# A change to a kernel

A Trainium2 kernel in raw Bass. Each change is traced through the code before it is run; then its result is given, and at the end why.

## The inputs

From the reference program:

~~~python
kernel_name = 'mk_xattn_ffn_d2_seqx_r8_5f6793'
~~~

The reference program's inputs, by name, type and shape:

~~~text
x: float32 [2, 256, 512]
ctx_4096: float32 [2, 512, 512]
mask_BxSxS2_ff0: float32 [2, 256, 512]
L0_xattn_x1_scale: float32 [1]
L0_xattn_x1_zp: float32 [1]
L0_xattn_x2_scale: float32 [1]
L0_xattn_x2_zp: float32 [1]
L0_ffn_w_gate: float32 [1376, 512]
L0_ffn_w_up: float32 [1376, 512]
L0_ffn_w_down: float32 [512, 1376]
L1_xattn_wq: float32 [512, 4096]
L1_xattn_wk: float32 [512, 1024]
L1_xattn_wv: float32 [512, 1024]
L1_xattn_wo: float32 [4096, 512]
L1_ffn_gate_w: float32 [1376, 512]
L1_ffn_up_w: float32 [1376, 512]
L1_ffn_down_w: float32 [512, 1376]
L1_ffn_gate_scale: float32 []
L1_ffn_up_scale: float32 []
L1_ffn_down_scale: float32 []
~~~

## The kernel

This version passes the check below. Parts that the changes do not touch are left out, as marked.

~~~python
from contextlib import ExitStack
import numpy as np
import concourse.bass as bass
from concourse import mybir
ALU = mybir.AluOpType
ACT = mybir.ActivationFunctionType
AX = mybir.AxisListType
F32 = mybir.dt.float32
F32R = mybir.dt.float32r
BF16 = mybir.dt.bfloat16
FP8 = mybir.dt.float8e4
U32 = mybir.dt.uint32
U16 = mybir.dt.uint16
I32 = mybir.dt.int32
P = 128
BATCH, SEQ, D, CTX = 2, 256, 512, 512
TOK = BATCH * SEQ
NT = TOK // P
KD = D // P
CTOK = BATCH * CTX
NCT = CTOK // P
NH, NKV, DH = 32, 8, 128
# ... lines 23 to 26 left out
NMX = 3 * NI
MXT = 4
NFULL = NMX // MXT
NCH = NFULL + 1
CH = MXT * D
# ... lines 32 to 49 stand in the diff
LIFT = 2.0 ** 22
FLOOR = 1.5 * 2.0 ** 20
HALF = 2 * D
NSLOT = 4
# ... lines 54 to 61 left out
        self.sem, self.n = sem, 0
# ... lines 63 to 65 left out
def after(eng, sem, value):
    if isinstance(value, int) and value <= 0:
        return
    eng.wait_ge(sem, value)
# ... lines 70 to 73 left out
def build(nc, x, ctx_rows, ctx_cols, mask, scalars, ident, rope_k, rope_q, mxw, mxw_last,
          wk, wv, wq, wo, gate_w, up_w, down_w, k_scr, v_scr, out):
    with ExitStack() as ctx:
        def sem(name):
            return ctx.enter_context(nc.semaphore(name))
        def sb(name, shape, dt, scope=ctx):
            return scope.enter_context(nc.sbuf_tensor(name, shape, dt))
        ps = ctx.enter_context(nc.psum_tensor("ps", [P, 8 * 512], F32))
        psb = ps[:].bitcast(BF16)
        def bank(n, cols=512):
            return ps[:, n * 512:n * 512 + cols]
        def query_bank(head):
            return bank(7 if isinstance(head, int) and head == 1 else 6)
# ... lines 87 to 90 left out
        X = sb("X", [P, NT, D], F32)
        ropeK = sb("ropeK", [P, 2, CTX], F32)
# ... lines 93 to 96 left out
        sc = sb("sc", [P, 8], F32)
# ... lines 98 to 103 left out
        with ExitStack() as a:
            ctxT = sb("ctxT", [P, KD, CTOK], F32, a)
            wk_sb = sb("wk_sb", [P, 2, KD, DH], F32, a)
            k_st = sb("k_st", [P, NSLOT, CTX], F32, a)
            wv_sb = sb("wv_sb", [P, KD, NKV * DH], F32, a)
            v_st = sb("v_st", [P, NSLOT, 512], F32, a)
# ... lines 110 to 124 left out
            with ExitStack() as b:
                ctx_f = sb("ctx_f", [P, NCT, D], F32, b)
                q2 = sb("q2", [P, NCT, D], BF16, b)
            with ExitStack() as b:
                sb("skip_ctx_f", [P, NCT, D], F32, b)
                k_swp = sb("k_swp", [P, 2, CTX], F32, b)
            with ExitStack() as b:
                silu0 = sb("silu0", [P, 2, 512], F32, b)
                int0 = sb("int0", [P, IPAD], F32, b)
                f6 = sb("f6", [P, NT * D], FP8, b)
                f6c = sb("f6c", [P, NT * D], BF16, b)
                int_q = sb("int_q", [P, 2, IPAD], BF16, b)
                int_T = sb("int_T", [P, 2, IPAD], BF16, b)
        with ExitStack() as a:
            wo_sb = sb("wo_sb", [P, 2, 2, 2, D], F32R, a)
            ffn_raw = sb("ffn_raw", [P, 2, 3, D], F32, a)
            mask_sb = sb("mask_sb", [P, NT, CTX], F32, a)
            xt = sb("xt", [P, 2, KD, TOK], F32R, a)
            kr = sb("kr", [P, 2, CTX], F32, a)
            kr_swp = sb("kr_swp", [P, 2, CTX], F32, a)
            vr = sb("vr", [P, 2, 4, DH], F32, a)
            kt = sb("kt", [P, 2, 2, CTX], F32R, a)
# ... lines 147 to 155 left out
            prob = sb("prob", [P, NTILE, CTX], F32, a)
# ... lines 157 to 160 left out
        with ExitStack() as a:
            sb("skip_raw_mask", [P, 8 * D + 6 * D + NT * CTX], F32, a)
            xt_again = sb("xt_again", [P, 2, KD, TOK], F32R, a)
            fw = sb("fw", [P, 2, 3, 2, D], F32R, a)
            silu1 = sb("silu1", [P, 2, 512], F32, a)
# ... lines 166 to 172 stand in the diff
        wk_in = [sem(f"wk_in{i}") for i in range(2)]
        mx_in = [sem(f"mx_in{i}") for i in range(NRAW)]
# ... lines 175 to 179 left out
        q1_ready, q2_ready = sem("q1_ready"), sem("q2_ready")
# ... lines 181 to 188 left out
        mx_ready, mx_turned, mx_kept = sem("mx_ready"), sem("mx_turned"), sem("mx_kept")
        k_sums, k_cosed, k_swapped = sem("k_sums"), sem("k_cosed"), sem("k_swapped")
        k_sined, k_roped, k_copied = sem("k_sined"), sem("k_roped"), sem("k_copied")
        key_cosed, key_sined, key_roped = sem("key_cosed"), sem("key_sined"), sem("key_roped")
        k_stored = [sem(f"k_stored{i}") for i in range(NSLOT)]
        v_sums, v_copied = sem("v_sums"), sem("v_copied")
        v_stored = [sem(f"v_stored{i}") for i in range(NSLOT)]
        f6_step, f6_clipped = sem("f6_step"), sem("f6_clipped")
        gu_sums, silu_ready, inter_ready = sem("gu_sums"), sem("silu_ready"), sem("inter_ready")
        intq_ready, intq_turned, intT_ready = sem("intq_ready"), sem("intq_turned"), sem("intT_ready")
# ... lines 199 to 218 left out
        g1_sums, u1_sums, silu1_ready, int1_ready = sem("g1_sums"), sem("u1_sums"), sem("silu1_ready"), sem("int1_ready")
        int1h_ready, int1_split = sem("int1h_ready"), sem("int1_split")
# ... lines 221 to 240 stand in the diff
                return keys_out(i, j)
            if kind == "v":
# ... lines 243 to 248 left out
        def _(sp):
            def mx_load(i):
                after(sp, mx_free, 2 * (i - NRAW + 1))
                if i == NFULL:
                    sp.dma_start(mx_raw[:, i % NRAW, 0:D], mxw_last).then_inc(mx_in[i % NRAW], 16)
                else:
                    sp.dma_start(mx_raw[:, i % NRAW], mxw[i]).then_inc(mx_in[i % NRAW], 16)
            def k_load(i):
                after(sp, k_sums, 2 * (i - 1))
# ... lines 258 to 264 stand in the diff
                sp.wait_ge(v_copied, seq + 1)
                sp.dma_start(v_scr[4 * n:4 * n + 4, :, i].rearrange("g p c -> p g c"),
                             v_st[:, seq % NSLOT].rearrange("p (g c) -> p g c", g=4)).then_inc(v_stored[seq % NSLOT], 16)
            def stores(units):
                for kind, i, j in units:
                    if kind == "k":
                        key_store(i, j)
                    else:
                        value_store(i, j)
            def ctxT_load(b):
                sp.dma_start(ctxT[:, :, b * CTX:(b + 1) * CTX], ctx_cols[:, b * CTX:(b + 1) * CTX].rearrange("(k p) c -> p k c", p=P)).then_inc(ctxT_in[b], 16)
# ... lines 276 to 304 stand in the diff
            for slot in range(NSLOT):
                sp.wait_ge(k_stored[slot], 16 * ((11 - slot + NSLOT - 1) // NSLOT))
                sp.wait_ge(v_stored[slot], 16 * 2 * NCT // NSLOT)
            def wq_load(h, par):
                if within(h, NH):
                    after(sp, wq_split, h - 1)
                    sp.dma_start(wq_raw[:, par], wq[bass.ds(h, 1)].rearrange("o p k c -> (o p) k c")).then_inc(wq_in[par], 16)
# ... lines 312 to 315 left out
            def keys_load(g, b):
                if within(g, NKV):
                    after(sp, k_split, 2 * (g - 1) + b + 1)
                    rows = k_scr[bass.ds(g, 1), b].rearrange("o p c -> (o p) c")
                    sp.dma_start(kr[:, b], rows).then_inc(kr_in[b], 16)
                    if not first_keys(g):
                        sp.dma_start(kr_swp[0:64, b], rows[64:128]).then_inc(kr_in[b], 16)
                        sp.dma_start(kr_swp[64:128, b], rows[0:64]).then_inc(kr_in[b], 16)
            def values_load(g, b):
                if within(g, NKV):
                    after(sp, v_split, 2 * (g - 1) + b + 1)
                    sp.dma_start(vr[:, b], v_scr[bass.ds(g, 1), :, 4 * b:4 * b + 4].rearrange("o p t c -> (o p) t c")).then_inc(vr_in[b], 16)
            def unit(U, u, g):
# ... lines 329 to 348 left out
            for i, b in LATE_KEYS[:4]:
                key_store(i, b)
            sp.wait_ge(ffn0_done, NT)
            for U in range(4):
                unit(U, U, 0)
                if U == 0:
                    key_store(*LATE_KEYS[4])
            for slot in range(NSLOT):
                sp.wait_ge(k_stored[slot], 16 * 2 * NKV // NSLOT)
            with sp.Fori(1, NKV - 1) as g:
                for u in range(4):
                    unit(4 * g + u, u, g)
            for U in range(NUNIT - 4, NUNIT):
                unit(U, U % 4, NKV - 1)
# ... lines 363 to 380 left out
        def _(pe):
            mm = nc.tensor.matmul
            def take(unit):
                n = place[unit]
                if n >= len(ROTATE):
                    pe.wait_ge(*drained(rotation[n - len(ROTATE)]))
                return rotating(unit)
            def turn_quantised(turn):
                for h in range(2):
                    n = take(("q", turn, h))
                    for k in range(2):
                        for t in range(NT):
                            last = nc.tensor.transpose(bank16(n, HALF)[:, k * TOK + t * P:k * TOK + (t + 1) * P],
                                                       q1[:, t, (2 * h + k) * P:(2 * h + k + 1) * P], idb[:])
                    last.then_inc(q1_turned, 1)
            def attention0(b):
                pe.wait_ge(q2_ready, b + 1)
                n = take(("l", b, 0))
                for k in range(KD):
                    last = mm(bank(n), ones[:], q2[:, 4 * b + k], start=(k == 0), stop=(k == KD - 1))
                last.then_inc(l0_sums, 1)
                for t in range(2):
                    n = take(("l", b, t + 1))
                    for k in range(KD):
                        last = mm(bank(n), q1T[:, k, (2 * b + t) * P:(2 * b + t + 1) * P], q2[:, 4 * b + k], start=(k == 0), stop=(k == KD - 1))
                    last.then_inc(l0_sums, 1)
            def mx_turn(i, h):
                pe.wait_ge(mx_ready, i + 1)
                after(pe, mx_kept, 2 * i + h)
                for t in range(1 if i == NFULL else 2):
                    for k in range(KD):
                        lo = t * D + k * P
                        last = nc.tensor.transpose(bank16(0, HALF)[:, lo:lo + P],
                                                   mx_w[:, i % 2, h * HALF + lo:h * HALF + lo + P], idb[:])
                last.then_inc(mx_turned, 1)
            def key_part(i, b, n, parts):
                for k in parts:
                    last = mm(bank(n), wk_sb[:, i % 2, k], ctxT[:, k, b * CTX:(b + 1) * CTX], start=(k == 0), stop=(k == KD - 1))
# ... lines 419 to 425 left out
            def values(i, h, n):
# ... lines 427 to 430 left out
                for k in range(KD):
                    last = mm(bank(n), ctxT[:, k, i * P:(i + 1) * P], wv_sb[:, k, h * 512:(h + 1) * 512], start=(k == 0), stop=(k == KD - 1))
# ... lines 433 to 440 left out
            keys(0, 0, 0)
            for i in range(NFULL):
# ... lines 443 to 449 stand in the diff
                if i > 0:
                    mx_turn(i - 1, 1)
                if i == Q_AT:
                    pe.wait_ge(q1_ready, NT)
                    turn_quantised(0)
                if i == L0_AT - 1:
                    pe.wait_ge(q1T_ready, 2)
# ... lines 457 to 464 stand in the diff
            slices = [(0, 4), (4, 8), (8, 11)]
            def gate_up(t):
                for c, (lo, hi) in enumerate(slices):
# ... lines 468 to 470 left out
                    for m in range(2):
                        for k in range(KD):
                            last = mm(bank(4 + 2 * (n % 2) + m, w).rearrange("p (t c) -> p t c", c=P), q1T[:, k, t * P:(t + 1) * P],
# ... lines 474 to 494 left out
            def down(t):
                pe.wait_ge(intT_ready, t + 1)
                if t == 1:
                    pe.wait_ge(*keys_out(*LATE_KEYS[0]))
                after(pe, ffn0_done, t - 1)
                for c in range(NI):
# ... lines 501 to 508 stand in the diff
            late_keys(0, range(2, 4))
            pe.wait_ge(mx_kept, 2 * NFULL + 1)
# ... lines 511 to 522 left out
            def turn_rows(turn, banks):
                for t in range(NT):
# ... lines 525 to 527 left out
                    for k in range(KD):
                        last = nc.tensor.transpose(bank(banks[k])[:, t * P:(t + 1) * P], xhat[:, t, k * P:(k + 1) * P], idf[:])
# ... lines 530 to 536 left out
            def score(U, u, j, g):
# ... lines 538 to 545 left out
                if isinstance(U, int) and n == 1:
                    pe.wait_ge(*keys_out(*LATE_KEYS[3]))
# ... lines 548 to 550 left out
            def turn_probs(U, u, j):
# ... lines 552 to 557 left out
                if isinstance(V, int) and n < 2:
                    pe.wait_ge(*keys_out(*LATE_KEYS[2 + 2 * n]))
# ... lines 560 to 576 left out
            def query(U, u, j):
# ... lines 578 to 585 left out
                for n in range(4 * j - 4, 4 * j):
                    k, l, r = steps[n]
                    if isinstance(H, int) and H == 0 and n == 0:
                        pe.wait_ge(*keys_out(*LATE_KEYS[1]))
# ... lines 590 to 611 left out
            def unit(U, u, g):
# ... lines 613 to 632 left out
            def gate_up1(c, p):
                pe.wait_ge(fw_split, 2 * c + 1)
                after(pe, int1_ready, c - 1)
                for m, done in ((0, g1_sums), (1, u1_sums)):
                    for k in range(KD):
                        if isinstance(c, int) and c == 0 and m == 0:
                            pe.wait_ge(xtl_ready, KD + k + 1)
                        last = three(bank(2 * m + p), [fw[:, p, m, s, k * P:(k + 1) * P] for s in range(2)],
                                     [xt_again[:, s, k] for s in range(2)], k == 0, k == KD - 1)
                    last.then_inc(done, 1)
            def down1(c, p):
                pe.wait_ge(fw_split, 2 * c + 2)
                pe.wait_ge(int1_split, c + 1)
                for t in range(NT):
                    last = three(bank(4 + t), [int1s[:, p, s, t * P:(t + 1) * P] for s in range(2)],
# ... lines 648 to 661 left out
        def _(act):
            copy = nc.scalar.copy
            def keep_quantised(turn):
                for h in range(2):
                    act.wait_ge(q1_turned, 2 * turn + h + 1)
                    copy(q1T[:, 2 * h:2 * h + 2].rearrange("p k c -> p (k c)"), bank16(rotating(("q", turn, h)), HALF)).then_inc(q1T_ready, 1)
# ... lines 668 to 673 stand in the diff
                slot = (2 * i + b) % NSLOT
                after(act, k_stored[slot], 16 * (i // 2))
# ... lines 676 to 684 stand in the diff
                slot = seq % NSLOT
                after(act, v_stored[slot], 16 * (seq // NSLOT))
                copy(v_st[:, slot], bank(rotating(("v", i, h)))).then_inc(v_copied, 1)
            def mx_keep(i, h):
                n = 1 if i == NFULL else 2
                act.wait_ge(mx_turned, 2 * i + h + 1)
                copy(WT[:, MXT * i + 2 * h:MXT * i + 2 * h + n].rearrange("p t c -> p (t c)"), bank16(0, n * D)).then_inc(mx_kept, 1)
            def mx_lift(i, h):
                n = D if i == NFULL else HALF
# ... lines 694 to 697 left out
            def rows_scale():
                rows = xhat[:].rearrange("p t d -> p (t d)")
                act.wait_ge(ln_ready, NT)
                act.wait_ge(scal_step, 8)
                nc.scalar.activation(rows, rows, ACT.Identity, bias=sc[:, 1:2], scale=sx[:, 0:1]).then_inc(q1_scaled, 1)
                act.wait_ge(q1_scaled, 1)
                nc.scalar.activation(rows, rows, ACT.Identity, bias=sx[:, 6:7]).then_inc(q1_rounded, 1)
            def rows_keep():
                act.wait_ge(q1_clipped, 1)
                for t in range(NT):
# ... lines 708 to 720 stand in the diff
                kind, i, j = unit
                if kind == "k":
                    copy_keys(i, j)
# ... lines 724 to 746 stand in the diff
                copy_unit(STEPS[i][1][0])
# ... lines 748 to 760 stand in the diff
                    n = 3 * t + c
                    act.wait_ge(gu_sums, n + 1)
                    after(act, inter_ready, n - 1)
                    nc.scalar.activation(silu0[:, n % 2, 0:w], bank(4 + 2 * (n % 2), w), ACT.Silu).then_inc(silu_ready, 1)
            def keep_inter(t):
                act.wait_ge(intq_turned, t + 1)
                after(act, down_sums, t - 1)
                copy(int_T[:, t % 2], bank16(0, IPAD)).then_inc(intT_ready, 1)
            silu(0)
            mx_keep(NFULL - 1, 0)
            mx_keep(NFULL - 1, 1)
            silu(1)
            mx_keep(NFULL, 0)
            copy_keys(*LATE_KEYS[0])
# ... lines 775 to 778 left out
            copy_keys(*LATE_KEYS[1])
            keep_inter(NT - 1)
            copy_keys(*LATE_KEYS[2])
            def rows_high(turn, dst):
                for k in range(KD):
                    act.wait_ge(xh_turned, 4 * turn + k + 1)
                    copy(dst[:, 0, k], bank(ROW_BANKS[turn][k])).then_inc(xth_ready, 1)
            act.wait_ge(kr_in[0], 16)
            copy(kt[:, 0, 0], kr[:, 0]).then_inc(kh_ready, 1)
            act.wait_ge(kr_in[1], 16)
            copy(kt[:, 0, 1], kr[:, 1]).then_inc(kh_ready, 1)
            nc.scalar.activation(rsum[:, 0:1], sc[:, 0:1], ACT.Exp, scale=0.0)
            rows_high(0, xt)
            copy_keys(*LATE_KEYS[3])
# ... lines 793 to 801 left out
            def probs_high(U, u, j):
# ... lines 803 to 809 left out
                copy(pT[:, v % 2, 0, :, i * P:(i + 1) * P], bank(2 + i % 2).rearrange("p (k c) -> p k c", k=4)).then_inc(ph_ready, 1)
            def unit(U, u, g):
                for j in range(4):
                    if j == 0 and within(U + 2, NH):
# ... lines 814 to 817 left out
                        copy(q_swp[64:128], query_bank(H)[0:64]).then_inc(q_swapped, 1)
                        if isinstance(U, int) and U == 0:
                            copy_keys(*LATE_KEYS[4])
                    if j == 3 and within(U - 2, NUNIT):
# ... lines 822 to 824 left out
                        copy(oT[:, u % 2, 0], bank(4 + u % 2)).then_inc(oh_ready, 1)
                    probs_high(U, u, j)
                    exponent(U, u, j)
                    if j == 2 and within(U + 2, NH):
# ... lines 829 to 831 left out
                        copy(qt[:, par // 2, par % 2, 0], q_cos[:]).then_inc(qh_ready, 1)
                    if j == 1 and u == 3 and not first_keys(g + 1) and within(g + 1, NKV):
                        act.wait_ge(key_roped, 2 * g + 1)
                        after(act, scores, 4 * U)
                        copy(kt[:, 0, 0], kr[:, 0]).then_inc(kh_ready, 1)
                    if j == 1 and u == 0 and not first_keys(g) and within(g, NKV):
                        act.wait_ge(key_roped, 2 * g)
                        after(act, scores, 4 * U)
                        copy(kt[:, 0, 1], kr[:, 1]).then_inc(kh_ready, 1)
                    if j == 3 and u < 2 and within(g, NKV):
                        act.wait_ge(vr_in[u], 16 * (g + 1))
                        after(act, pv_sums, U - 1)
                        copy(vt[:, 0, u], vr[:, u]).then_inc(vh_ready, 1)
            for U in range(-3, 4):
                unit(U, U % 4, U // 4)
            with act.Fori(1, NKV - 1) as g:
                for u in range(4):
                    unit(4 * g + u, u, g)
            for U in range(NUNIT - 4, NUNIT + 3):
                unit(U, U % 4, U // 4)
            def silu_slice(c, p):
                act.wait_ge(g1_sums, c + 1)
                after(act, int1_ready, c - 1)
                nc.scalar.activation(silu1[:, p], bank(p), ACT.Silu, scale=sc[:, 4:5]).then_inc(silu1_ready, 1)
            def inter_high(c, p):
                act.wait_ge(int1_ready, c + 1)
                after(act, u1_sums, c + 1)
                copy(int1s[:, p, 0], int1[:, p]).then_inc(int1h_ready, 1)
# ... lines 860 to 868 left out
        def _(pool):
            tt = nc.gpsimd.tensor_tensor
# ... lines 871 to 873 left out
            def width(i):
                return D if i == NFULL else CH
            def scale_in(i):
                pool.wait_ge(mx_scale, i + 1)
                n, p = width(i), i % NRAW
                tt(blocks(mx_raw[:, p, 0:n]), blocks(mx_raw[:, p, 0:n]), over(mx_r[:, p, 0:n // BLK], n // BLK), ALU.mult).then_inc(mx_scaled, 1)
            def scale_out(i):
                pool.wait_ge(mx_rounded, i + 1)
                after(pool, mx_turned, 2 * (i - 1))
                n, p, e = width(i), i % 2, i % NRAW
                tt(blocks(mx_w[:, p, 0:n]), blocks(mx_q[:, p, 0:n]), over(mx_e[:, e, 0:n // BLK], n // BLK), ALU.mult).then_inc(mx_ready, 1)
# ... lines 885 to 905 stand in the diff
                fp6_out(int_q[:, t % 2], IPAD, t + 1, intq_ready)
            def split(high, low, raw, h_done, l_done, count):
                pool.sem_inc(pool_past_wait, 1)
                nc.gpsimd.tensor_scalar(high, raw, 1.0, 1.0, ALU.mult, ALU.mult).then_inc(h_done, 1)
                pool.wait_ge(h_done, count)
                tt(low, raw, high.bitcast(F32), ALU.subtract).then_inc(l_done, 1)
            def unit(U, u, g):
                for j in range(4):
                    V, v, i = (U, u, j - 1) if j else (U - 1, (u - 1) % 4, 3)
                    if within(V, NUNIT):
                        pool.wait_ge(inverse, 4 * V + i + 1)
                        pool.sem_inc(pool_past_wait, 1)
                        nc.gpsimd.tensor_scalar(prob[:, i], prob[:, i], rinv[:, i:i + 1], 1.0, ALU.mult, ALU.mult).then_inc(probs, 1)
                    if j == 0 and within(U + 2, NH):
                        pool.wait_ge(q_swapped, U + 3)
                        tt(q_swp[:].rearrange("p (b c) -> p b c", b=BATCH), q_swp[:].rearrange("p (b c) -> p b c", b=BATCH),
                           ropeQ[:, 1].unsqueeze(1).to_broadcast([P, BATCH, SEQ]), ALU.mult).then_inc(q_sined, 1)
# ... lines 923 to 928 left out
                    if j == 3 and u in (1, 2) and within(g + 1, NKV) and not first_keys(g + 1):
                        b = u - 1
                        pool.wait_ge(kr_in[b], 48 * g + 64)
                        tt(kr[:, b], kr[:, b], ropeK[:, 0], ALU.mult).then_inc(key_cosed, 1)
                        tt(kr_swp[:, b], kr_swp[:, b], ropeK[:, 1], ALU.mult).then_inc(key_sined, 1)
                    if j == 2 and within(U - 1, NH):
# ... lines 935 to 937 left out
                        if isinstance(H, int) and H == 0:
                            pool.wait_ge(k_sums, 2 * NKV)
# ... lines 940 to 952 left out
            def split_gate_up(c, p, turn):
# ... lines 954 to 956 left out
                for m in range(2):
                    nc.gpsimd.tensor_scalar(fw[:, p, m, 0], ffn_raw[:, p, m], 1.0, 1.0, ALU.mult, ALU.mult).then_inc(fwh_ready, 1)
                pool.wait_ge(fwh_ready, 3 * c + 2)
                tt(fw[:, p, 0:2, 1], ffn_raw[:, p, 0:2], fw[:, p, 0:2, 0].bitcast(F32), ALU.subtract).then_inc(fw_split, 1)
            def split_down(c, p):
                after(pool, d1_sums, NT * (c - 1))
                pool.sem_inc(pool_past_wait, 1)
                nc.gpsimd.tensor_scalar(fw[:, p, 2, 0], ffn_raw[:, p, 2], 1.0, 1.0, ALU.mult, ALU.mult).then_inc(fwh_ready, 1)
                pool.wait_ge(fwh_ready, 3 * c + 3)
                tt(fw[:, p, 2, 1], ffn_raw[:, p, 2], fw[:, p, 2, 0].bitcast(F32), ALU.subtract).then_inc(fw_split, 1)
# ... lines 967 to 979 left out
        def _(dve):
            tt, ts, stt = nc.vector.tensor_tensor, nc.vector.tensor_scalar, nc.vector.scalar_tensor_tensor
# ... lines 982 to 987 left out
            def row_stats(t):
                ln.mark(nc.vector.bn_stats(stats[:, t], X[:, t]))
# ... lines 990 to 996 left out
            def standardise(lo, hi):
                dve.wait_ge(ln_step, ln.n)
                var, r, step = var_eps[:, lo:hi], rstd[:, lo:hi], newton[:, lo:hi]
                chain(ln, ts(var, meanvar[:, lo:hi, 1], 1e-5, None, ALU.add))
                chain(ln, ts(r.bitcast(I32), var.bitcast(I32), -0.5, float(0x5F3759DF), ALU.mult, ALU.add))
                for _ in range(3):
                    chain(ln, stt(step, r, -0.5, r, ALU.mult, ALU.mult))
                    chain(ln, tt(step, step, var, ALU.mult))
                    chain(ln, stt(r, step, 1.5, r, ALU.add, ALU.mult))
                for t in range(lo, hi):
                    ts(xhat[:, t], X[:, t], meanvar[:, t, 0:1], rstd[:, t:t + 1], ALU.subtract, ALU.mult).then_inc(ln_ready, 1)
            def layernorm():
                for t in range(NT):
                    row_stats(t)
                normalise(0, NT)
# ... lines 1012 to 1019 stand in the diff
                scal.mark(ts(sx[:, 2:3], sc[:, 1:2], -1.0, 128.0, ALU.mult, ALU.add))
                chain(scal, ts(sx[:, 3:4], sc[:, 3:4], -1.0, 128.0, ALU.mult, ALU.add))
                scal.mark(tt(sx[:, 4:5], sc[:, 0:1], sc[:, 2:3], ALU.mult))
# ... lines 1023 to 1028 stand in the diff
            def clip_context(b):
                dve.wait_ge(q2_rounded, b + 1)
                rows_b = rows(ctx_f[:, 4 * b:4 * b + 4])
                ts(rows_b, rows_b, ROUND, ROUND + 255.0, ALU.max, ALU.min).then_inc(q2_clipped, 1)
            def sum_rows():
                dve.wait_ge(q1_ready, NT)
                chain(quant, ts(rs1[:, 1], rs1[:, 0], sx[:, 3:4], None, ALU.mult))
            def attention0(b):
                dve.wait_ge(l0_sums, 3 * b + 1)
                ts(col[:], bank(rotating(("l", b, 0))), sx[:, 5:6], sx[:, 2:3], ALU.add, ALU.mult).then_inc(l0_read, 1)
                dve.wait_ge(l0_read, 3 * b + 1)
                for t in range(2):
                    dve.wait_ge(l0_sums, 3 * b + t + 2)
                    stt(xhat[:, 2 * b + t], bank(rotating(("l", b, t + 1))), rs1[:, 1, 2 * b + t:2 * b + t + 1], col[:], ALU.add, ALU.add).then_inc(l0_read, 1)
                dve.wait_ge(l0_read, 3 * b + 3)
                for t in range(2 * b, 2 * b + 2):
                    stt(X[:, t], xhat[:, t], sx[:, 4:5], X[:, t], ALU.mult, ALU.add).then_inc(l0_done, 1)
            def width(i):
                return D if i == NFULL else CH
            def mx_peaks(i):
                p, n = i % NRAW, width(i)
                dve.wait_ge(mx_in[p], 16 * (i // NRAW + 1))
                nc.vector.tensor_reduce(mx_amax[:, 0:n // BLK], blocks(mx_raw[:, p, 0:n]), AX.X, ALU.max, apply_absolute_value=True).then_inc(mxa_step, 1)
            def mx_exponents(i):
# ... lines 1053 to 1057 left out
                ts(mx_r[:, p, 0:m].bitcast(I32), mx_e[:, p, 0:m].bitcast(I32), -1.0, -(2.0 ** 24), ALU.mult, ALU.add).then_inc(mx_scale, 1)
            def mx_round(i, h):
                p, n = i % 2, D if i == NFULL else HALF
                v = mx_raw[:, i % NRAW, h * HALF:h * HALF + n]
                lo = LIFT_BANK[h] * 1024
                lifted = psb[:, lo:lo + 2 * n].rearrange("p (n h) -> p n h", h=2)[:, :, 1]
                dve.wait_ge(mx_lifted, 2 * i + h + 1)
                stt(v, lifted, FLOOR, v, ALU.max, ALU.add).then_inc(mx_added, 1)
                dve.wait_ge(mx_added, 2 * i + h + 1)
                after(dve, mx_ready, i - 1)
                stt(mx_q[:, p, h * HALF:h * HALF + n], lifted, FLOOR, v, ALU.max, ALU.subtract).then_inc(mx_free, 1)
            def mx_clip(i):
# ... lines 1070 to 1085 stand in the diff
                chain(f6s, ts(f6_amax[:, 0:m], f6_amax[:, 0:m], 2.0 ** -100, None, ALU.max))
                chain(f6s, ts(f6_amax[:, 0:m].bitcast(U32), f6_amax[:, 0:m].bitcast(U32), EXP_MASK, None, ALU.bitwise_and))
                chain(f6s, ts(f6_r[:, 0:m].bitcast(I32), f6_amax[:, 0:m].bitcast(I32), -1.0, float(0x7F000000), ALU.mult, ALU.add))
                chain(f6s, ts(f6_r[:, 0:m], f6_r[:, 0:m], 2.0 ** -4, None, ALU.mult))
                chain(f6s, tt(blocks(f6[:, 0:n]), blocks(src), over(f6_r[:, 0:m], m), ALU.mult, saturate=False))
            def fp6_clip(n, earlier):
                m = n // BLK
                for s, count in earlier:
# ... lines 1094 to 1111 stand in the diff
                    clip_rows()
                if i == 2:
                    sum_rows()
# ... lines 1115 to 1134 stand in the diff
                for c, (lo, hi) in enumerate(bounds):
                    n = 3 * t + c
                    dve.wait_ge(silu_ready, n + 1)
                    tt(int0[:, lo:hi], silu0[:, n % 2, 0:hi - lo], bank(5 + 2 * (n % 2), hi - lo), ALU.mult).then_inc(inter_ready, 1)
            def inter_quantise(t):
                dve.wait_ge(inter_ready, 3 * t + 3)
                fp6(int0[:], IPAD)
                fp6_clip(IPAD, [(q1_ready, NT + 1), (intq_ready, t)])
            def add_down(t):
                dve.wait_ge(down_sums, t + 1)
                tt(X[:, t], bank(2 + t % 2), X[:, t], ALU.add).then_inc(ffn0_done, 1)
# ... lines 1146 to 1162 left out
            def rows_low(turn, dst):
                for k in range(KD):
                    dve.wait_ge(xth_ready, 4 * turn + k + 1)
                    tt(dst[:, 1, k], bank(ROW_BANKS[turn][k]), dst[:, 0, k].bitcast(F32), ALU.subtract).then_inc(xtl_ready, 1)
            rows_low(0, xt)
            for b in range(BATCH):
                dve.wait_ge(kh_ready, b + 1)
                tt(kt[:, 1, b], kr[:, b], kt[:, 0, b].bitcast(F32), ALU.subtract).then_inc(k_split, 1)
            dve.wait_ge(mask_in, 16)
            def unit(U, u, g):
                for j in range(4):
                    if j % 2 == 1 and within(U - 3, NUNIT):
# ... lines 1175 to 1177 left out
                        tt(X[:, tile], project_bank(V, i), X[:, tile], ALU.add).then_inc(proj_added, 1)
# ... lines 1179 to 1182 left out
                    if j == 3 and within(U - 2, NUNIT):
                        dve.wait_ge(oh_ready, U - 1)
                        tt(oT[:, u % 2, 1], bank(4 + u % 2), oT[:, u % 2, 0].bitcast(F32), ALU.subtract).then_inc(o_split, 1)
# ... lines 1186 to 1201 left out
                    if j == 0 and within(U + 2, NH):
# ... lines 1203 to 1207 left out
                        tt(q_cos[:].rearrange("p (b c) -> p b c", b=BATCH), query_bank(H).rearrange("p (b c) -> p b c", b=BATCH),
                           ropeQ[:, 0].unsqueeze(1).to_broadcast([P, BATCH, SEQ]), ALU.mult).then_inc(q_cosed, 1)
# ... lines 1210 to 1214 left out
                    if j == 1 and within(U + 2, NH):
                        dve.wait_ge(q_sined, U + 3)
                        dve.wait_ge(q_cosed, U + 3)
                        tt(q_cos[:], q_cos[:], q_swp[:], ALU.add).then_inc(q_roped, 1)
                    if j == 2 and within(U + 2, NH):
                        par = (u + 2) % 4
                        dve.wait_ge(qh_ready, U + 3)
                        tt(qt[:, par // 2, par % 2, 1], q_cos[:], qt[:, par // 2, par % 2, 0].bitcast(F32), ALU.subtract).then_inc(q_split, 1)
                    if j == 2 and u in (3, 0) and not first_keys(g + 1 if u == 3 else g) and within(g + 1 if u == 3 else g, NKV):
                        b = 0 if u == 3 else 1
                        dve.wait_ge(kh_ready, 2 * (g + 1) + 1 if u == 3 else 2 * g + 2)
                        tt(kt[:, 1, b], kr[:, b], kt[:, 0, b].bitcast(F32), ALU.subtract).then_inc(k_split, 1)
                    if (u, j) in ((2, 2), (3, 0)) and within(g + 1, NKV) and not first_keys(g + 1):
# ... lines 1228 to 1230 left out
                        tt(kr[:, b], kr[:, b], kr_swp[:, b], ALU.add).then_inc(key_roped, 1)
                    if j == 0 and u in (1, 2) and within(g, NKV):
                        b = u - 1
                        dve.wait_ge(vh_ready, 2 * g + b + 1)
                        tt(vt[:, 1, b], vr[:, b], vt[:, 0, b].bitcast(F32), ALU.subtract).then_inc(v_split, 1)
# ... lines 1236 to 1242 left out
            def inter1(c, p):
                dve.wait_ge(silu1_ready, c + 1)
                dve.wait_ge(u1_sums, c + 1)
                stt(int1[:, p], bank(2 + p), sc[:, 5:6], silu1[:, p], ALU.mult, ALU.mult).then_inc(int1_ready, 1)
                dve.wait_ge(int1h_ready, c + 1)
                tt(int1s[:, p, 1], int1[:, p], int1s[:, p, 0].bitcast(F32), ALU.subtract).then_inc(int1_split, 1)
# ... lines 1249 to 1257 left out
            for t in range(NT):
                dve.wait_ge(d1_sums, NT * (NI - 1) + t + 1)
                stt(res[:, t], bank(4 + t), sc[:, 6:7], X[:, t], ALU.mult, ALU.add).then_inc(res_ready, 1)
# ... lines 1261 to 1266 left out
def kernel(x, ctx_4096, mask_BxSxS2_ff0, L0_xattn_x1_scale, L0_xattn_x1_zp, L0_xattn_x2_scale, L0_xattn_x2_zp,
# ... lines 1268 to 1308 left out
    k_scr = nc.dram_tensor("k_scr", (NKV, BATCH, P, CTX), F32, kind="Internal").ap()
# ... lines 1310 to 1314 left out
~~~

## The check

Each version is built for the chip and then run in the instruction-level simulator with its race detector on. The run must end, and the outputs must be finite and agree with the reference within bounds. A version can fail by a data race, a semaphore race, a deadlock, NaN or inf, wrong values, a read of memory that it has not written, or a refusal by the build. The simulator fills memory that was never written with NaN and refuses most reads of bytes that still belong to an earlier tile.

## Change 1, to the kernel above

~~~diff
--- before.py
+++ after.py
@@ -32,18 +32,18 @@
 ROW_BANKS = ([4, 5, 0, 7], [4, 5, 6, 7])
 STEPS = (
     ([("v", 0, 0), ("v", 1, 0), ("v", 2, 0), ("v", 3, 0)], [("k", 0, 1)]),
-    ([("v", 0, 1), ("v", 1, 1)], [("k", 1, 0)]),
-    ([("k", 1, 1), ("v", 2, 1)], [("k", 2, 0)]),
-    ([("v", 3, 1), ("k", 2, 1)], [("v", 4, 0)]),
-    ([("v", 4, 1), ("k", 3, 0)], [("k", 3, 1)]),
-    ([("v", 5, 0), ("v", 5, 1)], [("k", 4, 0)]),
-    ([("k", 4, 1), ("v", 6, 0)], [("v", 6, 1)]),
-    ([("v", 7, 0), ("v", 7, 1)], [("k", 5, 0)]),
+    ([("v", 0, 1), ("v", 1, 1), ("k", 1, 0)], [("k", 1, 1)]),
+    ([("v", 2, 1), ("k", 2, 0)], [("v", 3, 1)]),
+    ([("k", 2, 1), ("v", 4, 0)], [("v", 4, 1)]),
+    ([("k", 3, 0), ("k", 3, 1)], [("v", 5, 0)]),
+    ([("v", 5, 1), ("k", 4, 0)], [("k", 4, 1)]),
+    ([("v", 6, 0), ("v", 6, 1)], [("v", 7, 0)]),
+    ([("v", 7, 1)], [("k", 5, 0)]),
 )
 LATE_KEYS = ((5, 1), (6, 0), (6, 1), (7, 0), (7, 1))
 LATE_BANK = (3, 6, 2, 1, 3)
 VALUES = [unit[1:] for step in STEPS for part in step for unit in part if unit[0] == "v"]
-KEYS_AT = {1: 2, 3: 3, 4: 4, 5: 5}
+KEYS_AT = {1: 2, 2: 3, 4: 4, 5: 5}
 Q_AT, L0_AT = 1, 4
 EXP_MASK = 0x7F800000
 ROUND = 1.5 * 2.0 ** 23
@@ -166,7 +166,8 @@
             int1 = sb("int1", [P, 2, 512], F32, a)
             int1s = sb("int1s", [P, 2, 2, 512], F32R, a)
             res = sb("res", [P, NT, D], F32, a)
-        x_in, id_in, sc_in, ctx_in = sem("x_in"), sem("id_in"), sem("sc_in"), sem("ctx_in")
+        x_in, id_in, sc_in = sem("x_in"), sem("id_in"), sem("sc_in")
+        ctx_in = [sem(f"ctx_in{i}") for i in range(2)]
         ctxT_in = [sem(f"ctxT_in{i}") for i in range(2)]
         wv_in = [sem(f"wv_in{i}") for i in range(2)]
         rk_in = sem("rk_in")
@@ -221,20 +222,21 @@
         d1_sums, res_ready, stored = sem("d1_sums"), sem("res_ready"), sem("stored")
         rotation = []
         for i in range(NFULL):
-            rotation += STEPS[i][0] + STEPS[i][1]
+            rotation += STEPS[i][0]
+            if i == NFULL - 1:
+                rotation += [("q", 1, 0), ("q", 1, 1)]
+            rotation += STEPS[i][1]
             if i == Q_AT:
                 rotation += [("q", 0, 0), ("q", 0, 1)]
             if i == L0_AT - 1:
                 rotation += [("l", 0, 0), ("l", 0, 1), ("l", 0, 2)]
             if i == L0_AT:
                 rotation += [("l", 1, 0), ("l", 1, 1), ("l", 1, 2)]
-        rotation += [("q", 1, 0), ("q", 1, 1)]
         place = {unit: n for n, unit in enumerate(rotation)}
         def rotating(unit):
             return ROTATE[place[unit] % len(ROTATE)]
         def keys_out(i, b):
-            n = 2 * i + b
-            return (k_roped, n + 1) if i == 0 else (k_copied, n - 1)
+            return k_copied, 2 * i + b + 1
         def drained(unit):
             kind, i, j = unit
             if kind == "k":
@@ -258,7 +260,10 @@
                 sp.dma_start(wk_sb[:, i % 2], wk[i]).then_inc(wk_in[i % 2], 16)
             def key_store(i, b):
                 slot = (2 * i + b) % NSLOT
-                sp.wait_ge(*keys_out(i, b))
+                if i == 0:
+                    sp.wait_ge(k_roped, b + 1)
+                else:
+                    sp.wait_ge(*keys_out(i, b))
                 sp.dma_start(k_scr[i, b], k_st[:, slot]).then_inc(k_stored[slot], 16)
             def value_store(i, n):
                 seq = VALUES.index((i, n))
@@ -276,29 +281,34 @@
             def wv_load(n):
                 sp.dma_start(wv_sb[:, :, n * 512:(n + 1) * 512],
                              wv[:, n * 512:(n + 1) * 512].rearrange("(k p) c -> p k c", p=P)).then_inc(wv_in[n], 16)
+            def ctx_load(b):
+                rows = slice(b * CTX, (b + 1) * CTX)
+                sp.dma_start(ctx_f[:, 4 * b:4 * b + 4], ctx_rows[rows, :].rearrange("(t p) d -> p t d", p=P)).then_inc(ctx_in[b], 16)
+            sp.dma_start(sc[:], scalars).then_inc(sc_in, 16)
             k_load(0)
             ctxT_load(0)
+            sp.dma_start(X[:], x.rearrange("(t p) d -> p t d", p=P)).then_inc(x_in, 16)
+            wv_load(0)
             mx_load(0)
-            sp.dma_start(X[:], x.rearrange("(t p) d -> p t d", p=P)).then_inc(x_in, 16)
-            sp.dma_start(sc[:], scalars).then_inc(sc_in, 16)
-            wv_load(0)
+            mx_load(1)
             sp.dma_start(idf[:], ident).then_inc(id_in, 16)
-            mx_load(1)
+            ctxT_load(1)
+            wv_load(1)
+            mx_load(2)
             sp.dma_start(ropeK[:], rope_k).then_inc(rk_in, 16)
-            ctxT_load(1)
-            mx_load(2)
-            wv_load(1)
             k_load(1)
-            key_store(0, 0)
+            ctx_load(0)
             stores(STEPS[0][0])
-            sp.dma_start(ctx_f[:], ctx_rows.rearrange("(t p) d -> p t d", p=P)).then_inc(ctx_in, 16)
             mx_load(NRAW)
-            stores(STEPS[0][1])
+            ctx_load(1)
             for i in range(1, NFULL):
                 if i in KEYS_AT:
                     k_load(KEYS_AT[i])
                 if i + NRAW <= NFULL:
                     mx_load(i + NRAW)
+                if i == 3:
+                    key_store(0, 0)
+                    key_store(0, 1)
                 stores(STEPS[i][0] + STEPS[i][1])
             k_load(6)
             sp.wait_ge(mx_turned, 2 * NFULL + 1)
@@ -443,7 +453,10 @@
                 project_context(STEPS[i][0])
                 if i == 1:
                     pe.wait_ge(consts_ready, 2)
-                    pe.wait_ge(k_roped, 1)
+                    pe.wait_ge(*keys_out(0, 0))
+                if i == NFULL - 1:
+                    pe.wait_ge(q1_ready, NT + 1)
+                    turn_quantised(1)
                 if i > 0:
                     mx_turn(i - 1, 0)
                 project_context(STEPS[i][1])
@@ -457,8 +470,6 @@
                     attention0(0)
                 if i == L0_AT:
                     attention0(1)
-            pe.wait_ge(q1_ready, NT + 1)
-            turn_quantised(1)
             pe.wait_ge(q1T_ready, 4)
             pe.wait_ge(mx_free, 2 * NFULL)
             pe.wait_ge(mx_kept, 12)
@@ -501,8 +512,8 @@
                     last = mm(bank(2 + t % 2), int_T[:, t % 2, c * P:(c + 1) * P], WT[:, 2 * NI + c], start=(c == 0), stop=(c == NI - 1))
                 last.then_inc(down_sums, 1)
             gate_up(0)
+            mx_turn(NFULL - 1, 0)
             late_keys(0, range(0, 2))
-            mx_turn(NFULL - 1, 0)
             mx_turn(NFULL - 1, 1)
             gate_up(1)
             mx_turn(NFULL, 0)
@@ -668,6 +679,8 @@
             def key_bank(i, b):
                 if (i, b) in LATE_KEYS:
                     return LATE_BANK[LATE_KEYS.index((i, b))]
+                if (i, b) == (0, 0):
+                    return 0
                 return rotating(("k", i, b))
             def copy_keys(i, b):
                 act.wait_ge(k_sums, 2 * i + b + 1)
@@ -676,9 +689,10 @@
                 copy(k_st[:, slot], bank(key_bank(i, b))).then_inc(k_copied, 1)
             def swap(b):
                 act.wait_ge(k_sums, b + 1)
-                n = 0 if b == 0 else rotating(("k", 0, b))
+                n = key_bank(0, b)
                 copy(k_swp[0:64, b], ps[64:128, n * 512:(n + 1) * 512])
                 copy(k_swp[64:128, b], ps[0:64, n * 512:(n + 1) * 512]).then_inc(k_swapped, 1)
+                copy_keys(0, b)
             def copy_values(i, h):
                 seq = VALUES.index((i, h))
                 act.wait_ge(v_sums, seq + 1)
@@ -708,13 +722,14 @@
                     nc.scalar.activation(q1[:, t], xhat[:, t], ACT.Identity, bias=sx[:, 7:8], accum_out=rs1[:, 0, t:t + 1]).then_inc(q1_ready, 1)
             def context_scale(b):
                 rows = ctx_f[:, 4 * b:4 * b + 4].rearrange("p t d -> p (t d)")
-                if b == 0:
-                    act.wait_ge(ctx_in, 16)
+                act.wait_ge(ctx_in[b], 16)
                 nc.scalar.activation(rows, rows, ACT.Identity, bias=sc[:, 3:4], scale=sx[:, 1:2]).then_inc(q2_scaled, 1)
                 act.wait_ge(q2_scaled, b + 1)
                 nc.scalar.activation(rows, rows, ACT.Identity, bias=sx[:, 6:7]).then_inc(q2_rounded, 1)
             def context_keep(b):
                 act.wait_ge(q2_clipped, b + 1)
+                if b == 0:
+                    act.wait_ge(k_roped, 2)
                 nc.scalar.activation(q2[:, 4 * b:4 * b + 4].rearrange("p t d -> p (t d)"), ctx_f[:, 4 * b:4 * b + 4].rearrange("p t d -> p (t d)"),
                                      ACT.Identity, bias=sx[:, 7:8]).then_inc(q2_ready, 1)
             def copy_unit(unit):
@@ -724,23 +739,29 @@
                 else:
                     copy_values(i, j)
             swap(0)
+            copy_values(0, 0)
+            copy_values(1, 0)
             mx_lift(0, 0)
             mx_lift(0, 1)
+            rows_scale()
+            copy_values(2, 0)
             act.wait_ge(id_in, 16)
             copy(idb[:], idf[:]).then_inc(consts_ready, 1)
-            copy_values(0, 0)
-            rows_scale()
-            copy_values(1, 0)
-            copy_values(2, 0)
             mx_lift(1, 0)
             copy_values(3, 0)
             mx_lift(1, 1)
+            swap(1)
             rows_keep()
-            swap(1)
             for i in range(1, NFULL):
                 copy_unit(STEPS[i][0][0])
                 mx_lift(i + 1, 0)
-                copy_unit(STEPS[i][0][1])
+                if i == 1:
+                    copy_unit(STEPS[i][0][1])
+                    context_scale(0)
+                for unit in STEPS[i][0][2 if i == 1 else 1:]:
+                    copy_unit(unit)
+                if i == NFULL - 1:
+                    keep_quantised(1)
                 if i + 1 < NFULL:
                     mx_lift(i + 1, 1)
                 mx_keep(i - 1, 0)
@@ -748,13 +769,11 @@
                 mx_keep(i - 1, 1)
                 if i == Q_AT:
                     keep_quantised(0)
-                    context_scale(0)
                 if i == 2:
                     context_keep(0)
                     context_scale(1)
                 if i == 3:
                     context_keep(1)
-            keep_quantised(1)
             widths = [512, 512, 384]
             def silu(t):
                 for c, w in enumerate(widths):
@@ -885,21 +904,26 @@
             def fp6_out(dst, n, turn, done):
                 pool.wait_ge(f6_clipped, turn + 1)
                 tt(blocks(dst), blocks(f6c[:, 0:n]), over(f6_e[:, 0:n // BLK], n // BLK), ALU.mult).then_inc(done, 1)
-            def key_sine(b):
+            def key_rotate(b):
+                if b == 0:
+                    pool.wait_ge(rk_in, 16)
                 pool.wait_ge(k_swapped, b + 1)
+                pool.wait_ge(*keys_out(0, b))
                 tt(k_swp[:, b], k_swp[:, b], ropeK[:, 1], ALU.mult).then_inc(k_sined, 1)
+                tt(k_st[:, b], k_st[:, b], ropeK[:, 0], ALU.mult).then_inc(k_cosed, 1)
+                pool.wait_ge(k_sined, b + 1)
+                pool.wait_ge(k_cosed, b + 1)
+                tt(k_st[:, b], k_st[:, b], k_swp[:, b], ALU.add).then_inc(k_roped, 1)
             scale_in(0)
-            pool.wait_ge(rk_in, 16)
-            key_sine(0)
             scale_in(1)
             for i in range(NFULL):
-                if i == 1:
-                    key_sine(1)
                 if i + 2 <= NFULL:
                     scale_in(i + 2)
-                scale_out(i)
                 if i == L0_AT + 2:
                     fp6_out(q1[:].rearrange("p t d -> p (t d)"), NT * D, 0, q1_ready)
+                scale_out(i)
+                if i in (1, 2):
+                    key_rotate(i - 1)
             scale_out(NFULL)
             for t in range(NT):
                 after(pool, intq_turned, t - 1)
@@ -1012,8 +1036,6 @@
             def rows(ap):
                 return ap.rearrange("p t d -> p (t d)")
             def quantise_rows():
-                dve.wait_ge(x_in, 16)
-                layernorm()
                 dve.wait_ge(sc_in, 16)
                 scal.mark(nc.vector.reciprocal(sx[:, 0:1], sc[:, 0:1]))
                 scal.mark(nc.vector.reciprocal(sx[:, 1:2], sc[:, 2:3]))
@@ -1023,6 +1045,8 @@
                 scal.mark(ts(sx[:, 5:6], sx[:, 3:4], float(D), None, ALU.mult))
                 scal.mark(nc.vector.memset(sx[:, 6:7], ROUND))
                 chain(scal, nc.vector.memset(sx[:, 7:8], -(ROUND + 128.0)))
+                dve.wait_ge(x_in, 16)
+                layernorm()
             def clip_rows():
                 dve.wait_ge(q1_rounded, 1)
                 ts(rows(xhat[:]), rows(xhat[:]), ROUND, ROUND + 255.0, ALU.max, ALU.min).then_inc(q1_clipped, 1)
@@ -1070,16 +1094,6 @@
                 p, n = i % 2, width(i)
                 dve.wait_ge(mx_free, 2 * i + (1 if i == NFULL else 2))
                 ts(mx_q[:, p, 0:n], mx_q[:, p, 0:n], 1.5, -1.5, ALU.min, ALU.max).then_inc(mx_rounded, 1)
-            def key_cosine(b):
-                n = 0 if b == 0 else rotating(("k", 0, b))
-                dve.wait_ge(rk_in, 16)
-                dve.wait_ge(k_swapped, b + 1)
-                tt(bank(n), bank(n), ropeK[:, 0], ALU.mult).then_inc(k_cosed, 1)
-            def key_rotate(b):
-                n = 0 if b == 0 else rotating(("k", 0, b))
-                dve.wait_ge(k_cosed, b + 1)
-                dve.wait_ge(k_sined, b + 1)
-                tt(k_st[:, b], bank(n), k_swp[:, b], ALU.add).then_inc(k_roped, 1)
             def fp6(src, n):
                 m = n // BLK
                 chain(f6s, nc.vector.tensor_reduce(f6_amax[:, 0:m], blocks(src), AX.X, ALU.max, apply_absolute_value=True))
@@ -1094,18 +1108,16 @@
                     after(dve, s, count)
                 ts(f6_e[:, 0:m], f6_amax[:, 0:m], 2.0 ** 4, None, ALU.mult)
                 ts(f6c[:, 0:n], f6[:, 0:n], 7.5 / 64, -7.5 / 64, ALU.min, ALU.max).then_inc(f6_clipped, 1)
+            quantise_rows()
             mx_peaks(0)
             mx_exponents(0)
-            quantise_rows()
             mx_peaks(1)
             mx_exponents(1)
             for i in range(NFULL):
                 mx_round(i, 0)
-                if i < 2:
-                    key_cosine(i)
                 mx_round(i, 1)
-                if i < 2:
-                    key_rotate(i)
+                if i in (L0_AT, L0_AT + 1):
+                    attention0(i - L0_AT)
                 if i + 2 <= NFULL:
                     mx_peaks(i + 2)
                 if i == 0:
@@ -1115,20 +1127,18 @@
                     clip_context(0)
                 if i == 3:
                     clip_context(1)
-                if i == L0_AT:
-                    attention0(0)
                 if i == L0_AT + 1:
-                    attention0(1)
                     dve.wait_ge(l0_done, NT)
                     layernorm()
                 if i == L0_AT + 2:
                     dve.wait_ge(ln_ready, 2 * NT)
                     fp6(rows(xhat[:]), NT * D)
                     fp6_clip(NT * D, [])
+                if i == NFULL - 1:
+                    mx_round(NFULL, 0)
                 mx_clip(i)
                 if i + 2 <= NFULL:
                     mx_exponents(i + 2)
-            mx_round(NFULL, 0)
             mx_clip(NFULL)
             bounds = [(0, 512), (512, 1024), (1024, IPAD)]
             def inter_products(t):
~~~

### Trace

1. The diff, in order.
- `STEPS` and `KEYS_AT`: key and value units are reordered, and `("k", 1, 1)` moves into step 1.
- `ctx_in` becomes two semaphores.
- `rotation` takes `("q", 1, *)` inside the last step.
- `keys_out` is `k_copied` at `2 * i + b + 1` for all keys.
- `key_store` waits `k_roped` when `i == 0`.
- SP: the load order changes and `ctx_load(b)` is new. The stores of keys (0,0) and (0,1) move to `if i == 3`.
- PE: bank 0 waits `keys_out(0, 0)`, `turn_quantised(1)` moves earlier, and `mx_turn(NFULL - 1, 0)` precedes `late_keys(0, range(0, 2))`.
- ACT: `swap` also calls `copy_keys(0, b)`, `context_keep(0)` waits `k_roped` 2, and the step order changes.
- Pool: `key_rotate` takes the whole rotation in `k_st`.
- DVE: the key work is removed, the scalars come before the layernorm, and `attention0` and `mx_round(NFULL, 0)` move.

2. `k_copied` counts. `swap(0)` runs `copy_keys(0, 0)` for count 1, and `swap(1)` runs `copy_keys(0, 1)` for count 2. The printed order of the rest in `STEPS` is (1,0), (1,1), (2,0), (2,1), (3,0), (3,1), (4,0), (4,1), (5,0), for counts 3 to 11. `LATE_KEYS` follow for 12 to 16. These match `2 * i + b + 1`: (2,0) gives 5 and (5,0) gives 11. ACT alone increments it, so the number names one copy.

3. Does bank 0 get overwritten by `mx_turn(0, 0)` before key (0,0) is read? PE waits `k_copied` 1. Both readers of the bank, the swap copies and the key copy, are on ACT, and `k_copied` belongs to the last of them. The Trainium skill's PSUM page calls the ScalarE queue strict FIFO. Pool no longer needs the bank at all: it reads `k_st` and `k_swp` in SBUF, which is legal for it. This closes on `pe.wait_ge(*keys_out(0, 0))`.

4. `k_swp` and `q2`. `skip_ctx_f` covers 8 * 512 * 4 = 16384 bytes, so `k_swp` (4096 bytes) lies on the first 4096 bytes of `q2`. Those are `q2[:, 0:4]`, 4 * 512 * 2 bytes. `context_keep(0)` writes exactly these, and now waits `k_roped` 2. Pool's final adds read `k_swp[:, 0]` and `k_swp[:, 1]`, and increments 1 and 2 come from those adds. Block 1 of `q2` lies outside the alias. Closed by the added wait.

5. Inside `key_rotate`: the sine writes `k_swp[:, b]` and the cosine rewrites `k_st[:, b]`, after `k_swapped` b+1 and `k_copied` b+1. The add waits both `k_sined` and `k_cosed` at b+1. `rk_in` 16 is waited when b is 0. DMA stores of slots 0 and 1 wait `k_roped`, so the unrotated copy is not stored.

6. The slots of `k_st`. `slot = (2 * i + b) % NSLOT` with `NSLOT = 4` gives: (0,0) slot 0, (0,1) slot 1, (1,0) slot 2, (1,1) slot 3, (2,0) slot 0, (2,1) slot 1. Each copy runs `after(act, k_stored[slot], 16 * (i // 2))`. For i = 0 or 1 the value is 0 and there is no wait. For (2,0) it is `k_stored[0]` at 16. Who supplies that 16, and when is it issued?

7. SP is traced through its loop. Before the loop it issues the loads and `stores(STEPS[0][0])`, which holds values only. The old `key_store(0, 0)` and `stores(STEPS[0][1])` are gone.
- i = 1: `k_load(2)`, then stores v(0,1), v(1,1), k(1,0), k(1,1). Keys wait `k_copied` 3 and 4, which need no slot release. These pass.
- i = 2: `k_load(3)` waits `k_sums` 4, reached after key (1,1). The test `if i == 3` is false. `stores` runs v(2,1) and then `key_store(2, 0)`, whose wait is `keys_out(2, 0)`, that is `k_copied` at 5.
- i = 3: only here would `key_store(0, 0)` and `key_store(0, 1)` be issued.

8. ACT in its i = 2 trip runs `copy_unit(("v", 2, 1))` and `mx_lift(3, 0)`. The slice `STEPS[2][0][1:]` then gives `copy_keys(2, 0)`. That waits `k_sums` 5 and then `k_stored[0]` 16. `k_copied` stands at 4 (keys (0,0), (0,1), (1,0), (1,1)). Increments of `k_stored[0]` come from `key_store` of (0,0), (2,0), (4,0) and (6,0) only. None has been issued.

9. The cycle: ACT's `copy_keys(2, 0)` needs `key_store(0, 0)`. SP issues that only after `key_store(2, 0)`, whose `sp.wait_ge` needs `k_copied` 5 from that same ACT copy. SP's instructions are a single stream and the wait blocks it. Could another engine raise `k_copied` to 5 or store slot 0? In the printed code, no. The pre-change order had `key_store(0, 0)` ahead of the loop, so its slot was released in time. With `NFULL` = 8 (eight entries in `STEPS`), trips 2 and 3 both exist. This holds on every schedule.

10. Does another fault strike before that point? `ctx_load(0)` and `ctx_load(1)` each use their own semaphore, waited as `ctx_in[b]` 16. The scalars on DVE wait `sc_in`, and `scal` still makes eight marks before `rows_scale` waits 8. ACT issues `context_scale(0)` in trip 1 after `rows_keep`, so the scales exist. The `k_load(2)` guard `k_sums` 2 protects `wk_sb` slot 0, whose last readers were key (0,0) and (0,1) matmuls. No race appears in these.

11. Late moves. `mx_clip(7)` waits `mx_free` 16, while `mx_round(8, 0)` now adds a 17th before it on DVE. That round writes parity 0 and the clip takes parity 1. Its `mx_ready` 7 comes from `scale_out(6)`, which needs only `mx_rounded` 7 from earlier trips. No cycle arises there. The contents of `ROTATE` and the bank waits inside `mx_lift` are left out, and the finding does not depend on them.

12. Weighing: the operands of the new Pool work are legal, and the alias of `k_swp` with `q2` is ordered. The order of SP stores against slot reuse closes a certain wait cycle at step 2. The forecast is that the run stops there, with SP on `k_copied` 5 and ACT on `k_stored[0]` 16, and the other engines starving behind them.

Verdict before the run: it deadlocks (chance of passing: 3 in 100).

### Result

The version deadlocked.

~~~text
DeadlockException: Deadlock detected!
simulate(): machine quiescent with 24 timeline(s) still parked — deadlock:
  core 0 I-2512: parked on SemWait { wait: SyncWait { sync_type: semaphore, id: 152, ant_name: Some("k_stored0"), wait_mode: sem_ge_imm, wait_value: Some(16), wait_reg: None }, receive_overhead_ns: 8 }
  core 0 I-3336: parked on SemWait { wait: SyncWait { sync_type: semaphore, id: 136, ant_name: Some("mx_scale"), wait_mode: sem_ge_imm, wait_value: Some(6), wait_reg: None }, receive_overhead_ns: 35 }
  core 0 I-4008: parked on SemWait { wait: SyncWait { sync_type: semaphore, id: 134, ant_name: Some("mx_lifted"), wait_mode: sem_ge_imm, wait_value: Some(8), wait_reg: None }, receive_overhead_ns: 7 }
  core 0 I-509: parked on SemWait { wait: SyncWait { sync_type: semaphore, id: 142, ant_name: Some("mx_kept"), wait_mode: sem_ge_imm, wait_value: Some(3), wait_reg: None }, receive_overhead_ns: 29 }
[cut]
~~~

## Trying a fix

Steps 6 to 9 found this fault: `k_stored0` at 16 in I-2512 is the release for `copy_keys(2, 0)`. SP's `k_copied` 5 is not printed, since the message is cut. The test `if i == 3:` set it off; both rotated stores must precede the step 2 stores.

~~~diff
--- before.py
+++ after.py
@@ -307,5 +307,5 @@
                 if i + NRAW <= NFULL:
                     mx_load(i + NRAW)
-                if i == 3:
+                if i == 2:
                     key_store(0, 0)
                     key_store(0, 1)
~~~

Trip 2 now stores slots 0 and 1 before `key_store(2, 0)`. `k_roped` 2 comes from Pool trip 2, whose rounds need the lifts of ACT trip 1 and `mx_load(4)`, issued in SP trip 1, so no new cycle forms. The totals 48, 48, 48 and 32 are unchanged. The risk is a fault in the later moves, such as `turn_quantised(1)` or `mx_round(NFULL, 0)`, that the deadlock hid; it weighs less than the closed cycle. Chance of passing: 85 in 100.

The patched version failed with a data race.

~~~text
PsumBankConflict: PSUM bank conflict (core 0): Activation READ(ps) and the earlier PE WRITE(ps) both use PSUM bank 7, partitions 0-31, and nothing orders them: the earlier instruction is PE instruction #291 and engine Activation is only synchronized with PE instructions through #268. Two engines may not access one 2048-byte PSUM bank within the same 32-partition quadrant at the same time, reads included and whether or not their bytes overlap (here partitions 0-127 on PE and 0-127 on Activation): the bank is one single-ported RAM per partition and the hardware does not arbitrate. On trn2 the NEFF runs to completion and NRT reports TRAINIUM_NC_ERROR_TYPE_PSUM_COLLISION (NRT_EXEC_COMPLETED_WITH_ERR, code 1004), a colliding read can return corrupted data and a colliding Activation or DVE write is mostly dropped; measured for every pairing of a PE write, an Activation read or write and a DVE read or write in one block, clean across quadrants and across banks. Order the two with a semaphore wait, or put them on different banks. (neuron-cc's scheduler fences such pairs, in a pass concourse 
~~~

### A second try, on top of the first

The first fault is gone; one that the deadlock hid now shows. The message, cut at its end, sets an Activation read of bank 7 beside PE #291, with Activation synchronized through PE #268. Counting PE's printed matmuls and transposes, #268 ends key (5, 0) and #289 to #292 are the second slice's up product in `gate_up(0)`, bank 7; the reader is thus `copy_keys(5, 0)`. Moving `keep_quantised(1)` ahead of that copy set this off: `pe.wait_ge(q1T_ready, 4)` no longer covers it, and `mx_kept` 12 is reached earlier too. Likely `ROTATE` gives place 35 bank 7. PE must wait `k_copied` 11 before `gate_up(0)`. The other last units, v(7,1) and both q units, are copied before `q1T_ready` 4. A PE wait leaves the ACT move intact.

~~~diff
--- before.py
+++ after.py
@@ -472,4 +472,5 @@
                     attention0(1)
             pe.wait_ge(q1T_ready, 4)
+            pe.wait_ge(*keys_out(5, 0))
             pe.wait_ge(mx_free, 2 * NFULL)
             pe.wait_ge(mx_kept, 12)
~~~

`keys_out(5, 0)` is `k_copied` 11, raised by the ACT copy that reads the bank. That copy needs only `mx_turn(6, 0)`, the key sum and `k_stored[2]` at 32 from keys (1,0) and (3,0), all issued before the new wait, so no cycle forms. Later `k_copied` increments come from the same engine in order. What remains is a hidden fault in left-out late lines, such as the lift banks; the matching instruction counts outweigh it. Chance of passing: 87 in 100.

The patched version passed the check.

The run confirms both cures together, though not on a chip. The new wait gives up overlap of the first slice and the second gate product with the copy; inside `gate_up`, before the second slice's up product, would do. Stores "must precede" fits (0,0) alone: (0,1) feeds a trip 3 copy. "needs only" omits `keep_quantised(1)`, ahead on ACT. The instruction counts also rest on left-out lines.

## Why change 1 failed

A ring slot is free only after its store, so that store may not stand in SP's stream behind a wait that needs the next copy into the slot, the one that reuses it. The earlier kernel issued `key_store(0, 0)` before the loop, ahead of every wait on a later key.

The second fault has its own rule, which the message states: two engines may not use one PSUM bank in the same quadrant unless something orders them. The earlier kernel ran `keep_quantised(1)` after the loop on ACT, behind the copy of (5,0), so PE's wait on `q1T_ready` covered that copy as well.

The deciding rule of the deadlock is in the code. A chip would likely hang too (not run): the Trainium skill's page on debugging hangs lists an unsatisfiable set of semaphore waits as a cause.

The trace in hindsight. The forecast was right, and steps 6 to 9 decided it; recounted, their counts hold. One clause of step 11 is false: `scale_out(6)` does not need only `mx_rounded` 7. It also waits `mx_turned` 10 and stands behind `fp6_out`, which waits `f6_clipped` 1. Both come from earlier instructions of PE and DVE that do not wait on it, so the step's finding of no cycle is unchanged. A clause of step 3 is false too: Pool did not use bank 0 before the change either. DVE did, in `key_cosine` and `key_rotate`, and that work is what moved to SBUF; the step's finding stands. The run of the patched version raised nothing against steps 4 and 5, but tested neither alone. Step 11 sets aside the left-out `ROTATE`, which is right for the deadlock only.

The trace did not examine one moved order: `keep_quantised(1)` now precedes the copy of (5,0). The first try's run showed the race that this hid, and the patched version passed once PE waited for that copy.

To carry over. When a store that frees a ring slot is moved later in one engine's stream, find the first copy that reuses the slot, and check that no wait that needs that copy stands ahead of the moved store. When a signalling instruction is moved earlier, list what its waiters had relied on it to cover, and check that each item is still ordered.
